# Prologue of the GNN kernel: first groups gather from x directly, with the setup of node ids, counts and zeros spread over engines

A Trainium2 kernel in raw Bass, reviewed for correctness before it was run.

## The reference

~~~python
import numpy as np
import jax
import jax.numpy as jnp
def _softmax(x, axis=-1):
    return jax.nn.softmax(x, axis=axis)
def _gelu(x):
    return jax.nn.gelu(x, approximate=True)
def _silu(x):
    return jax.nn.silu(x)
def _sigmoid(x):
    return jax.nn.sigmoid(x)
def _layernorm(x, axis=-1, eps=1e-05):
    m = jnp.mean(x, axis=axis, keepdims=True)
    v = jnp.var(x, axis=axis, keepdims=True)
    return (x - m) / jnp.sqrt(v + eps)
def _scatter_add(tgt, idx, src, axis=0):
    return tgt.at[idx].add(src)
def _segment_sum(src, seg, n):
    return jax.ops.segment_sum(src, seg, n)
kernel_name = 'mk_gnn_resnorm_d1_gnn_r8_602edb'
def setup_inputs(seed: int=0):
    np.random.seed(seed)
    _w = jnp.asarray
    def _rec_inputs():
        import jax
        import jax.numpy as jnp
        _gk = jax.random.key(seed)
        x = -0.0003713 + 1 * jax.random.normal(jax.random.fold_in(_gk, 1), (6250, 128), jnp.float32)
        _s = jax.random.randint(jax.random.fold_in(_gk, 2), (50000,), 0, 6250, jnp.int32)
        _d = jax.random.randint(jax.random.fold_in(_gk, 3), (50000,), 0, 6250, jnp.int32)
        _loop = jnp.arange(6250, dtype=jnp.int32)
        src = jnp.concatenate([_s, _d, _loop])
        dst = jnp.concatenate([_d, _s, _loop])
        _o = jnp.argsort(dst, stable=True)
        src = src[_o]
        dst = dst[_o]
        edge_attr_64 = 0.000102155 + 1.00015 * jax.random.normal(jax.random.fold_in(_gk, 11), (106250, 64), jnp.float32)
        edge_weight = jax.random.uniform(jax.random.fold_in(_gk, 13), (106250,), jnp.float32, 0.0, 0.999999)
        return (x, src, dst, edge_attr_64, edge_weight)
    x, src, dst, edge_attr_64, edge_weight = _rec_inputs()
    def _L0_gnn_setup():
        import jax, jax.numpy as jnp
        import numpy as np
        N_NODES = 12500
        N_EDGES = 62500
        IN_CH = 128
        EDGE_CH = 64
        def _glorot(key, shape):
            fan_in, fan_out = (shape[0], shape[1])
            lim = (6.0 / (fan_in + fan_out)) ** 0.5
            return jax.random.uniform(key, shape, jnp.float32, -lim, lim)
        key = jax.random.key(seed)
        ks = jax.random.split(key, 14)
        x = jax.random.normal(ks[0], (N_NODES, IN_CH), jnp.float32)
        edge_index = jax.random.randint(ks[1], (2, N_EDGES), 0, N_NODES, jnp.int64)
        edge_attr = jax.random.normal(ks[2], (N_EDGES, EDGE_CH), jnp.float32)
        timestamps = jax.random.uniform(ks[3], (N_EDGES,), jnp.float32)
        We1 = _glorot(ks[4], (EDGE_CH, 2 * EDGE_CH))
        be1 = jnp.zeros((2 * EDGE_CH,), jnp.float32)
        We2 = _glorot(ks[5], (2 * EDGE_CH, IN_CH))
        be2 = jnp.zeros((IN_CH,), jnp.float32)
        Wt = _glorot(ks[6], (1, IN_CH))
        bt = jnp.zeros((IN_CH,), jnp.float32)
        Wn1 = _glorot(ks[7], (2 * IN_CH, IN_CH))
        bn1 = jnp.zeros((IN_CH,), jnp.float32)
        Wn2 = _glorot(ks[8], (IN_CH, IN_CH))
        bn2 = jnp.zeros((IN_CH,), jnp.float32)
        return {'x': x, 'edge_index': edge_index, 'edge_attr': edge_attr, 'timestamps': timestamps, 'We1': We1, 'be1': be1, 'We2': We2, 'be2': be2, 'Wt': Wt, 'bt': bt, 'Wn1': Wn1, 'bn1': bn1, 'Wn2': Wn2, 'bn2': bn2}
    _L0_gnn_all = _L0_gnn_setup()
    _L0_gnn_in = {k: v for k, v in _L0_gnn_all.items() if k in ('We1', 'be1', 'We2', 'be2', 'Wt', 'bt', 'Wn1', 'bn1', 'Wn2', 'bn2')}
    del _L0_gnn_all
    return {'x': x, 'src': src, 'dst': dst, 'edge_attr_64': edge_attr_64, 'edge_weight': edge_weight, 'L0_gnn_We1': _L0_gnn_in['We1'], 'L0_gnn_be1': _L0_gnn_in['be1'], 'L0_gnn_We2': _L0_gnn_in['We2'], 'L0_gnn_be2': _L0_gnn_in['be2'], 'L0_gnn_Wt': _L0_gnn_in['Wt'], 'L0_gnn_bt': _L0_gnn_in['bt'], 'L0_gnn_Wn1': _L0_gnn_in['Wn1'], 'L0_gnn_bn1': _L0_gnn_in['bn1'], 'L0_gnn_Wn2': _L0_gnn_in['Wn2'], 'L0_gnn_bn2': _L0_gnn_in['bn2']}
def reference(x, src, dst, edge_attr_64, edge_weight, L0_gnn_We1, L0_gnn_be1, L0_gnn_We2, L0_gnn_be2, L0_gnn_Wt, L0_gnn_bt, L0_gnn_Wn1, L0_gnn_bn1, L0_gnn_Wn2, L0_gnn_bn2):
    import jax
    import jax.numpy as jnp
    def _L0_gnn_ref(x, edge_index, edge_attr, timestamps, We1, be1, We2, be2, Wt, bt, Wn1, bn1, Wn2, bn2):
        import jax, jax.numpy as jnp
        import numpy as np
        N_NODES = 12500
        N_EDGES = 62500
        IN_CH = 128
        EDGE_CH = 64
        def _glorot(key, shape):
            fan_in, fan_out = (shape[0], shape[1])
            lim = (6.0 / (fan_in + fan_out)) ** 0.5
            return jax.random.uniform(key, shape, jnp.float32, -lim, lim)
        ts = timestamps[:, None]
        ef = jax.nn.relu(edge_attr @ We1 + be1) @ We2 + be2
        tw = jax.nn.sigmoid(ts @ Wt + bt)
        ef = ef * tw
        row, col = (edge_index[0], edge_index[1])
        combined = jnp.concatenate([x[row], ef], axis=1)
        msg = jax.nn.relu(combined @ Wn1 + bn1) @ Wn2 + bn2
        out = jax.ops.segment_sum(msg, col, num_segments=x.shape[0])
        return out + x
    edge_index = jnp.stack([src, dst])
    x = _layernorm(x + _L0_gnn_ref(x, edge_index, edge_attr_64, edge_weight, L0_gnn_We1, L0_gnn_be1, L0_gnn_We2, L0_gnn_be2, L0_gnn_Wt, L0_gnn_bt, L0_gnn_Wn1, L0_gnn_bn1, L0_gnn_Wn2, L0_gnn_bn2), axis=-1)
    return x
_drawn_inputs = setup_inputs
def setup_inputs(seed=0):
    import zlib
    import numpy as np
    out = dict(_drawn_inputs(seed))
    spreads = {'L0_gnn_be1': (0.0, 0.1),
     'L0_gnn_be2': (0.0, 0.1),
     'L0_gnn_bt': (0.0, 0.678),
     'L0_gnn_bn1': (0.0, 0.1),
     'L0_gnn_bn2': (0.0, 0.1)}
    factors = {'edge_weight': 8.0, 'L0_gnn_Wt': 7.903}
    for name, (base, spread) in spreads.items():
        noise = np.random.default_rng([zlib.crc32(name.encode()), seed]).standard_normal(out[name].shape)
        drawn = base * np.exp(spread * noise) if base else spread * noise
        out[name] = jnp.asarray(drawn.astype(out[name].dtype))
    for name, factor in factors.items():
        out[name] = (out[name] * factor).astype(out[name].dtype)
    return out
~~~

## The kernel before

This version passed the check below.

~~~python
from contextlib import ExitStack
import concourse.bass as bass
from concourse import mybir
ALU = mybir.AluOpType
ACT = mybir.ActivationFunctionType
AX_X = mybir.AxisListType.X
F32 = mybir.dt.float32
BF16 = mybir.dt.bfloat16
I32 = mybir.dt.int32
DVE_ENGINE = mybir.EngineType.DVE
PE_ENGINE = mybir.EngineType.PE
P = 128
TILES = 4
GE = TILES * P
N_WEIGHTS = 11
SG = 4
SE = SG * GE
W = 64
EPS = 1e-5
NT = 125
BT = 4
XCH = 10
PARTS = 3
ORDER = [0, 2, 1, 3]
def gnn_kernel(nc, x, src, dst, edge_attr, edge_weight, We1, be1, We2, be2, Wt, bt, Wn1, bn1, Wn2, bn2, out):
    N, C = x.shape
    E, F = edge_attr.shape
    SUPERS = 1 + E // SE
    G = SUPERS * SG
    SHARED = SUPERS * SE - E
    BODY = 2 * SG
    TURNS = SUPERS // 2
    ROWS = [P, G - P]
    NTILES = N // NT
    BLOCKS = [(t, min(BT, NTILES - t)) for t in range(0, NTILES, BT)]
    CHUNKS = NTILES // XCH
    assert C == P and F == 64 and E % SE and SUPERS % 2 == 0 and P < G <= 2 * P
    assert N % NT == 0 and NTILES % XCH == 0 and 0 < SHARED <= GE
    table = nc.dram_tensor("node_table", (N, C), F32).ap()
    t_parts = nc.dram_tensor("t_parts", (PARTS, G, GE), BF16).ap()
    spans_dram = nc.dram_tensor("spans_dram", (G, 2), I32).ap()
    with ExitStack() as ctx:
        def sb(name, shape, dt=F32):
            return ctx.enter_context(nc.sbuf_tensor(name, shape, dt))
        def psum(name, shape):
            return ctx.enter_context(nc.psum_tensor(name, shape, F32))
        def sem(name):
            return ctx.enter_context(nc.semaphore(name))
        ident = sb("ident", [P, P])
        ones_parts = sb("ones_parts", [PARTS, P], BF16)
        node_ids = sb("node_ids", [P, N + W])
        we1 = sb("we1", [P, C])
        we2 = sb("we2", [P, C])
        wn1 = sb("wn1", [P, 2, C])
        wn2 = sb("wn2", [P, C])
        be1_c, be2_c, wt_c, bt_c = (sb(n, [P, 1]) for n in ("be1_c", "be2_c", "wt_c", "bt_c"))
        bn1_all = sb("bn1_all", [P, C])
        bn2_all = sb("bn2_all", [P, C])
        x_sb = sb("x_sb", [NT, NTILES, C])
        table_sb = sb("table_sb", [NT, 3, BT, C])
        sums = sb("sums", [P, N + W])
        counts = sb("counts", [P, N + W])
        stats = sb("stats", [NT, NTILES, 6])
        mean_var = sb("mean_var", [NT, NTILES, 2])
        std, rstd, shift = (sb(n, [NT, NTILES]) for n in ("std", "rstd", "shift"))
        eps_c = sb("eps_c", [P, 1])
        src_rows = sb("src_rows", [P, 2, GE], I32)
        dst_rows = sb("dst_rows", [P, 2, GE], I32)
        t_split = sb("t_split", [P, 2, PARTS, GE], BF16)
        span_f = sb("span_f", [P, 2, 2])
        span_i = sb("span_i", [P, 2, 2], I32)
        src_e = sb("src_e", [P, G + BODY, TILES])
        dst_e = sb("dst_e", [P, G, TILES])
        spans = sb("spans", [1, G, 2], I32)
        widths = sb("widths", [1, G])
        widest = sb("widest", [1, SUPERS], I32)
        ea = [sb(f"ea{i}", [P, SG, TILES * F]) for i in range(2)]
        tp = [sb(f"tp{i}", [PARTS, SG, GE], BF16) for i in range(2)]
        idx = [sb(f"idx{i}", [P, SG * TILES], I32) for i in range(2)]
        eaT = sb("eaT", [P, 2, 2, P])
        h1 = sb("h1", [P, 2, 2, GE // 2])
        tw = sb("tw", [P, 2, GE])
        efw = sb("efw", [P, 2, GE])
        gathered = sb("gathered", [P, BODY, GE])
        pre = sb("pre", [P, 2, GE])
        h = sb("h", [P, BODY, GE])
        onehot = sb("onehot", [P, 2, TILES, W])
        onehot_more = sb("onehot_more", [P, TILES, W])
        hits = sb("hits", [P, 2, W])
        hits_more = sb("hits_more", [P, W])
        ids_f = h[:, 0:4, :].rearrange("p (a b) e -> p a b e", a=2)
        t_left = h[:, 4:6, :]
        t_rows = h[:, 6:8, :]
        xT = efw[:, :, :].rearrange("p b (t n) -> p b t n", t=BT)
        psT = psum("psT", [P, 2, P])
        psH = psum("psH", [P, 2, 512])
        psB = psum("psB", [P, GE])
        psE = psum("psE", [P, GE])
        psM = psum("psM", [P, GE])
        psA = psum("psA", [P, 512])
        psX = psum("psX", [P, 512])
        banks = [psE, psM]
        weights_in, src_in, dst_in, t_in = (sem(n) for n in ("weights_in", "src_in", "dst_in", "t_in"))
        x_in = [sem(f"x_in{i}") for i in range(CHUNKS)]
        table_out = [sem(f"table_out{i}") for i in range(3)]
        t_out, span_out, spans_in = sem("t_out"), sem("span_out"), sem("spans_in")
        edges_in = [sem(f"edges_in{i}") for i in range(2)]
        gather_in = [sem(f"gather_in{i}") for i in range(BODY)]
        y_out = sem("y_out")
        ident_ready, ones_ready, node_ids_ready, tables_zero = (
            sem(n) for n in ("ident_ready", "ones_ready", "node_ids_ready", "tables_zero"))
        xT_ps, xT_ready, table_ps, table_ready = (sem(n) for n in ("xT_ps", "xT_ready", "table_ps", "table_ready"))
        src_cast, dst_cast, dst_masked = sem("src_cast"), sem("dst_cast"), sem("dst_masked")
        ids_ps, src_e_ready, dst_e_ready = sem("ids_ps"), sem("src_e_ready"), sem("dst_e_ready")
        split_step, span_found, span_ready, spans_ready = (
            sem(n) for n in ("split_step", "span_found", "span_ready", "spans_ready"))
        idx_ready = sem("idx_ready")
        eaT_ps, eaT_ready, h1_ps, h1_ready = (sem(n) for n in ("eaT_ps", "eaT_ready", "h1_ps", "h1_ready"))
        t_ps, tw_ready, ef_ps, efw_ready = (sem(n) for n in ("t_ps", "tw_ready", "ef_ps", "efw_ready"))
        msg_ps, pre_ready, h_ready = (sem(n) for n in ("msg_ps", "pre_ready", "h_ready"))
        onehot_ready, hits_ready, counts_added = (sem(n) for n in ("onehot_ready", "hits_ready", "counts_added"))
        sum_ps, sums_added = sem("sum_ps"), sem("sums_added")
        more_onehot, more_hits, more_counted, more_sum, more_added = (
            sem(n) for n in ("more_onehot", "more_hits", "more_counted", "more_sum", "more_added"))
        y_ps, y_ready, stats_ready, moments_ready = (sem(n) for n in ("y_ps", "y_ready", "stats_ready", "moments_ready"))
        std_ready, rstd_ready, shift_ready, y_done = (sem(n) for n in ("std_ready", "rstd_ready", "shift_ready", "y_done"))
        block = ctx.enter_context(nc.Block())
        x_tiles = x.rearrange("(t n) c -> n t c", n=NT)
        out_tiles = out.rearrange("(t n) c -> n t c", n=NT)
        table_tiles = table.rearrange("(t n) c -> n t c", n=NT)
        def wait(eng, semaphore, value):
            if not (isinstance(value, int) and value <= 0):
                eng.wait_ge(semaphore, value)
        def live(i, k, lag):
            return not isinstance(i, int) or (k >= lag if i == 0 else k < lag)
        def main_loop(eng, step, depth):
            for k in range(BODY):
                step(0, k)
            with eng.Fori(1, TURNS) as i:
                for k in range(BODY):
                    step(i, k)
            for k in range(depth):
                step(TURNS, k)
        def span_of(engine, g):
            return (nc.values_load(spans[0:1, bass.ds(g, 1), 0], engines=(engine,), min_val=0, max_val=N - 1),
                    nc.values_load(spans[0:1, bass.ds(g, 1), 1], engines=(engine,), min_val=0, max_val=N - 1))
        def least_of(engine, g):
            return nc.values_load(spans[0:1, bass.ds(g, 1), 0], engines=(engine,), min_val=0, max_val=N - 1)
        def by_group(a):
            return [a[E - SE:E].rearrange("(g e) -> g e", e=GE),
                    a[0:(P - SG) * GE].rearrange("(g e) -> g e", e=GE),
                    a[(P - SG) * GE:(G - SG) * GE].rearrange("(g e) -> g e", e=GE)]
        @block.sync
        def _(sp):
            def load_rows(tile, a, landed):
                last, first, second = by_group(a)
                sp.dma_start(tile[0:SG, 0, :], last).then_inc(landed, 16)
                sp.dma_start(tile[SG:P, 0, :], first).then_inc(landed, 16)
                sp.dma_start(tile[0:ROWS[1], 1, :], second).then_inc(landed, 16)
            load_rows(src_rows, src, src_in)
            for c in range(CHUNKS):
                sp.dma_start(x_sb[:, c * XCH:(c + 1) * XCH, :],
                             x_tiles[:, c * XCH:(c + 1) * XCH, :]).then_inc(x_in[c], 16)
                if c == 0:
                    load_rows(dst_rows, dst, dst_in)
                if c == 1:
                    load_rows(t_rows, edge_weight, t_in)
            sp.wait_ge(span_ready, 2)
            for b in range(2):
                sp.dma_start(spans_dram[b * P:b * P + ROWS[b], :], span_i[0:ROWS[b], b, :]).then_inc(span_out, 16)
            sp.wait_ge(span_out, 32)
            sp.dma_start(spans[:, :, :], spans_dram.rearrange("(a g) k -> a g k", a=1)).then_inc(spans_in, 16)
            sp.wait_ge(split_step, 12)
            for b in range(2):
                sp.dma_start(t_parts[:, b * P:b * P + ROWS[b], :].rearrange("k g e -> g k e"),
                             t_split[0:ROWS[b], b, :, :]).then_inc(t_out, 16)
            def load_super(m, slot, start):
                if not isinstance(m, int):
                    sp.wait_ge(eaT_ps, (m - 1) * SG)
                    sp.wait_ge(t_ps, (m - 1) * SG)
                sp.dma_start(ea[slot][:, :, :],
                             edge_attr[bass.ds(start, SE), :].rearrange("(g p j) f -> p g (j f)", p=P, j=TILES))\
                    .then_inc(edges_in[slot], 16)
                if isinstance(m, int) and m == 0:
                    sp.wait_ge(t_out, 32)
                sp.dma_start(tp[slot][:, :, :], t_parts[:, bass.ds(m * SG, SG), :]).then_inc(edges_in[slot], 16)
            load_super(0, 0, E - SE)
            load_super(1, 1, 0)
            with sp.Fori(1, TURNS) as i:
                load_super(i * 2, 0, i * (2 * SE) - SE)
                load_super(i * 2 + 1, 1, i * (2 * SE))
            for c in range(CHUNKS):
                sp.wait_ge(y_done, (c + 1) * XCH)
                sp.dma_start(out_tiles[:, c * XCH:(c + 1) * XCH, :],
                             x_sb[:, c * XCH:(c + 1) * XCH, :]).then_inc(y_out, 16)
            sp.wait_ge(y_out, 16 * CHUNKS)
        @block.gpsimd
        def _(pool):
            pool.memset(ident[:, :], 0.0).then_inc(ident_ready, 1)
            pool.wait_ge(ident_ready, 1)
            pool.affine_select(out=ident[:, :], in_=ident[:, :], compare_op=ALU.not_equal, fill=1.0,
                               base=0, pattern=[[-1, P]], channel_multiplier=1).then_inc(ident_ready, 1)
            pool.memset(ones_parts[:, :], 1.0).then_inc(ones_ready, 1)
            pool.memset(eps_c[:, :], EPS).then_inc(ones_ready, 1)
            pool.iota(node_ids[:, :], pattern=[[1, N + W]], base=0, channel_multiplier=0,
                      allow_small_or_imprecise_dtypes=True).then_inc(node_ids_ready, 1)
            pool.memset(sums[:, :], 0.0).then_inc(tables_zero, 1)
            pool.memset(counts[:, :], 0.0).then_inc(tables_zero, 1)
            for r in range(3):
                pool.wait_ge(table_out[r], 16 * len(BLOCKS[r::3]))
            def gather_super(m, slot):
                pool.wait_ge(idx_ready, m + 1)
                pool.nop(nofuse=True)
                for q in range(SG):
                    place = slot * SG + q
                    if not isinstance(m, int):
                        pool.wait_ge(pre_ready, (m - 2) * SG + (q + 1))
                        pool.nop(nofuse=True)
                    for t in range(TILES):
                        n = q * TILES + t
                        pool.indirect_dma_start(
                            gathered[:, place, t * C:(t + 1) * C], None, table,
                            bass.IndirectOffsetOnAxis(idx[slot][:, n:n + 1], 0)).then_inc(gather_in[place], 16)
            gather_super(0, 0)
            gather_super(1, 1)
            with pool.Fori(1, TURNS) as i:
                gather_super(i * 2, 0)
                gather_super(i * 2 + 1, 1)
        @block.scalar
        def _(act):
            col, row = "(c a) -> c a", "(a c) -> a c"
            loads = [(wn1[:, :, :], Wn1.rearrange("(a k) c -> k a c", k=P)),
                     (bn1_all[:, :], bn1.rearrange(row, a=1).to_broadcast([P, C])),
                     (we1[0:F, :], We1), (we1[F:2 * F, :], We1), (we2[:, :], We2),
                     (be1_c[:, :], be1.rearrange(col, a=1)), (be2_c[:, :], be2.rearrange(col, a=1)),
                     (bt_c[:, :], bt.rearrange(col, a=1)), (wt_c[:, :], Wt.rearrange("a c -> c a")),
                     (wn2[:, :], Wn2), (bn2_all[:, :], bn2.rearrange(row, a=1).to_broadcast([P, C]))]
            assert len(loads) == N_WEIGHTS
            for to, of in loads:
                act.dma_start(to, of).then_inc(weights_in, 16)
            def store_table(b):
                t0, n = BLOCKS[b]
                act.wait_ge(table_ready, b + 1)
                act.dma_start(table_tiles[:, t0:t0 + n, :], table_sb[:, b % 3, 0:n, :])\
                    .then_inc(table_out[b % 3], 16)
            for b, (t0, n) in enumerate(BLOCKS):
                act.wait_ge(xT_ps, b + 1)
                if b >= 2:
                    act.wait_ge(table_ps, b - 1)
                nc.scalar.activation(xT[:, b % 2, 0:n, 0:NT],
                                     psH[:, b % 2, :].rearrange("p (t n) -> p t n", t=BT)[:, 0:n, 0:NT],
                                     ACT.Copy).then_inc(xT_ready, 1)
                if b >= 1:
                    store_table(b - 1)
            store_table(len(BLOCKS) - 1)
            act.wait_ge(weights_in, 16 * N_WEIGHTS)
            def step(i, k):
                if live(i, k, 0) and not (isinstance(i, int) and i == TURNS):
                    g = i * BODY + k
                    act.wait_ge(eaT_ps, g + 1)
                    wait(act, h1_ps, g - 1)
                    nc.scalar.activation(eaT[:, k % 2, :, :], psT[:, :, :], ACT.Copy).then_inc(eaT_ready, 1)
                if live(i, k, 1):
                    g = i * BODY + (k - 1)
                    act.wait_ge(h1_ps, g + 1)
                    wait(act, ef_ps, g - 1)
                    nc.scalar.activation(h1[:, (k - 1) % 2, :, :], psH[:, :, 0:GE // 2], ACT.Relu,
                                         bias=be1_c[:, :]).then_inc(h1_ready, 1)
                    act.wait_ge(t_ps, g + 1)
                    wait(act, efw_ready, g - 1)
                    nc.scalar.activation(tw[:, (k - 1) % 2, :], psB[:, :], ACT.Sigmoid, bias=bt_c[:, :],
                                         scale=wt_c[:, :]).then_inc(tw_ready, 1)
                if live(i, k, 3):
                    g = i * BODY + (k - 3)
                    act.wait_ge(pre_ready, g + 1)
                    if (k - 3) % SG == 0:
                        wait(act, sum_ps, g - SG)
                    nc.scalar.activation(h[:, (k - 3) % BODY, :], pre[:, (k - 3) % 2, :], ACT.Relu).then_inc(h_ready, 1)
            act.wait_ge(split_step, 12)
            act.wait_ge(ids_ps, 4)
            main_loop(act, step, 3)
            def normalize(b):
                t0, n = BLOCKS[b]
                act.wait_ge(shift_ready, b + 1)
                for t in range(t0, t0 + n):
                    nc.scalar.activation(x_sb[:, t, :], x_sb[:, t, :], ACT.Identity, bias=shift[:, t:t + 1],
                                         scale=rstd[:, t:t + 1]).then_inc(y_done, 1)
            act.wait_ge(ones_ready, 2)
            for b, (t0, n) in enumerate(BLOCKS):
                act.wait_ge(moments_ready, (t0 + n))
                nc.scalar.activation(std[:, t0:t0 + n], mean_var[:, t0:t0 + n, 1], ACT.Sqrt,
                                     bias=eps_c[0:NT, :]).then_inc(std_ready, 1)
                if b >= 1:
                    normalize(b - 1)
            normalize(len(BLOCKS) - 1)
        @block.tensor
        def _(pe):
            def transpose_ids(a, b, bank):
                rows = ids_f[0:ROWS[b], a, b, :].rearrange("g (p j) -> g j p", j=TILES)
                for q, j in enumerate(ORDER):
                    mm = nc.tensor.transpose(bank[:, q * P:q * P + ROWS[b]], rows[:, j, :],
                                             ident[0:ROWS[b], 0:ROWS[b]])
                mm.then_inc(ids_ps, 1)
            pe.wait_ge(ident_ready, 2)
            pe.wait_ge(src_cast, 2)
            transpose_ids(0, 0, psX)
            transpose_ids(0, 1, psA)
            def transpose_x(b):
                t0, n = BLOCKS[b]
                for c in range(t0 // XCH, (t0 + n - 1) // XCH + 1):
                    pe.wait_ge(x_in[c], 16)
                if b >= 2:
                    pe.wait_ge(xT_ready, b - 1)
                for q in range(n):
                    mm = nc.tensor.transpose(psH[:, b % 2, q * P:q * P + NT], x_sb[:, t0 + q, :], ident[0:NT, 0:NT])
                mm.then_inc(xT_ps, 1)
            def multiply_x(b):
                t0, n = BLOCKS[b]
                pe.wait_ge(xT_ready, b + 1)
                if b >= 2:
                    pe.wait_ge(table_ready, b - 1)
                for q in range(n):
                    mm = nc.tensor.matmul(banks[b % 2][0:NT, q * P:(q + 1) * P], xT[:, b % 2, q, 0:NT], wn1[:, 0, :],
                                          start=True, stop=True)
                mm.then_inc(table_ps, 1)
            transpose_x(0)
            pe.wait_ge(weights_in, 16 * N_WEIGHTS)
            for b in range(len(BLOCKS)):
                if b + 1 < len(BLOCKS):
                    transpose_x(b + 1)
                multiply_x(b)
            pe.wait_ge(dst_masked, 1)
            for b, bank in enumerate((psX, psA)):
                pe.wait_ge(src_e_ready, b + 1)
                transpose_ids(1, b, bank)
            windows = pe.alloc_register("pe_windows")
            pe.reg_mov(windows, 0)
            def more_windows(m, g, place):
                wide = nc.values_load(widest[0:1, bass.ds(m, 1)], engines=(PE_ENGINE,), min_val=0, max_val=N - 1)
                with pe.If(wide >= W):
                    wait(pe, sums_added, g)
                    for q in range(SG):
                        lo, hi = span_of(PE_ENGINE, m * SG + q)
                        with pe.If(hi - lo >= W):
                            with pe.Fori(lo + W, hi + 1, W):
                                pe.reg_add(windows, windows, 1)
                                n = pe.snap(windows, min_val=1)
                                pe.wait_ge(more_onehot, n)
                                for t in range(TILES):
                                    mm = nc.tensor.matmul(psA[:, 0:W], h[:, place + q, t * C:(t + 1) * C],
                                                          onehot_more[:, t, :], start=(t == 0), stop=(t == TILES - 1))
                                mm.then_inc(more_sum, 1)
                                pe.wait_ge(more_added, n)
            def step(i, k):
                if live(i, k, 0) and not (isinstance(i, int) and i == TURNS):
                    g = i * BODY + k
                    if k % SG == 0:
                        pe.wait_ge(edges_in[k // SG], i * 32 + 32)
                    wait(pe, eaT_ready, g)
                    for a in range(2):
                        mm = nc.tensor.transpose(psT[:, a, :], ea[k // SG][:, k % SG, a * P:(a + 1) * P], ident[:, :])
                    mm.then_inc(eaT_ps, 1)
                if live(i, k, 1):
                    g = i * BODY + (k - 1)
                    pe.wait_ge(eaT_ready, g + 1)
                    wait(pe, h1_ready, g)
                    for a in range(2):
                        mm = nc.tensor.matmul(psH[:, a, 0:GE // 2], we1[a * F:(a + 1) * F, :],
                                              eaT[a * F:(a + 1) * F, (k - 1) % 2, :, :], start=True, stop=True)
                    mm.then_inc(h1_ps, 1)
                    wait(pe, tw_ready, g)
                    nc.tensor.matmul(psB[:, :], ones_parts[:, :], tp[(k - 1) // SG % 2][:, (k - 1) % SG, :],
                                     start=True, stop=True).then_inc(t_ps, 1)
                if live(i, k, 2):
                    g = i * BODY + (k - 2)
                    pe.wait_ge(h1_ready, g + 1)
                    wait(pe, efw_ready, g)
                    nc.tensor.matmul(psE[:, :], we2[:, :], h1[:, (k - 2) % 2, :, :], start=True, stop=True)\
                        .then_inc(ef_ps, 1)
                if live(i, k, 3):
                    g = i * BODY + (k - 3)
                    pe.wait_ge(efw_ready, g + 1)
                    wait(pe, pre_ready, g)
                    for t in range(TILES):
                        mm = nc.tensor.matmul(psM[:, t * P:(t + 1) * P], efw[:, (k - 3) % 2, t * P:(t + 1) * P],
                                              wn1[:, 1, :], start=True, stop=True)
                    mm.then_inc(msg_ps, 1)
                if live(i, k, 4):
                    g = i * BODY + (k - 4)
                    pe.wait_ge(h_ready, g + 1)
                    if k % SG == SG - 1:
                        more_windows(i * 2 + (k - 4) // SG, g, (k - 4) // SG % 2 * SG)
                    pe.wait_ge(onehot_ready, g + 1)
                    wait(pe, sums_added, g)
                    for t in range(TILES):
                        mm = nc.tensor.matmul(psA[:, 0:W], h[:, (k - 4) % BODY, t * C:(t + 1) * C],
                                              onehot[:, (k - 4) % 2, t, :], start=(t == 0), stop=(t == TILES - 1))
                    mm.then_inc(sum_ps, 1)
            pe.wait_ge(dst_e_ready, 2)
            pe.wait_ge(table_ready, len(BLOCKS))
            pe.wait_ge(spans_ready, 2)
            pe.wait_ge(ones_ready, 1)
            main_loop(pe, step, 4)
            pe.wait_ge(sums_added, G)
            pe.wait_ge(counts_added, G)
            for b, (t0, n) in enumerate(BLOCKS):
                if b >= 2:
                    pe.wait_ge(y_ready, b - 1)
                for q in range(n):
                    at = slice((t0 + q) * NT, (t0 + q + 1) * NT)
                    rows = banks[b % 2][0:NT, q * P:(q + 1) * P]
                    nc.tensor.matmul(rows, sums[:, at], wn2[:, :], start=True, stop=False)
                    mm = nc.tensor.matmul(rows, counts[:, at], bn2_all[:, :], start=False, stop=True)
                mm.then_inc(y_ps, 1)
        @block.vector
        def _(dve):
            for a, rows, landed, cast in ((0, src_rows, src_in, src_cast), (1, dst_rows, dst_in, dst_cast)):
                dve.wait_ge(landed, 48)
                for b in range(2):
                    nc.vector.tensor_copy(ids_f[0:ROWS[b], a, b, :], rows[0:ROWS[b], b, :]).then_inc(cast, 1)
            nc.vector.memset(src_e[:, G:G + BODY, :], 0.0)
            def spread(ids, b, bank, ready):
                nc.vector.tensor_copy(ids[:, b * P:b * P + ROWS[b], :].rearrange("p g q -> p q g"),
                                      bank[:, :].rearrange("p (q g) -> p q g", q=TILES)[:, :, 0:ROWS[b]])\
                    .then_inc(ready, 1)
            def stage_indices(m, slot):
                nc.vector.tensor_copy(idx[slot][:, :], src_e[:, bass.ds(m * SG, SG), :].rearrange("p g q -> p (g q)"))\
                    .then_inc(idx_ready, 1)
            for b, bank in enumerate((psX, psA)):
                dve.wait_ge(ids_ps, b + 1)
                spread(src_e, b, bank, src_e_ready)
            dve.wait_ge(src_e_ready, 2)
            stage_indices(0, 0)
            stage_indices(1, 1)
            dve.wait_ge(dst_cast, 2)
            for b in range(2):
                for n, op in enumerate((ALU.min, ALU.max)):
                    nc.vector.tensor_reduce(span_f[0:ROWS[b], b, n:n + 1], ids_f[0:ROWS[b], 1, b, :], AX_X, op)\
                        .then_inc(span_found, 1)
            dve.wait_ge(span_found, 4)
            for b in range(2):
                nc.vector.tensor_copy(span_i[0:ROWS[b], b, :], span_f[0:ROWS[b], b, :]).then_inc(span_ready, 1)
            nc.vector.memset(ids_f[0:1, 1, 0, 0:SHARED], -1.0).then_inc(dst_masked, 1)
            dve.wait_ge(t_in, 48)
            def split_t(s):
                b, part = s % 2, s // 2
                R = ROWS[b]
                left = t_left[0:R, b, :]
                if s >= 2:
                    dve.wait_ge(split_step, s - 1)
                if part == 0:
                    ins = nc.vector.tensor_copy(
                        left.rearrange("g (o i p) -> g o i p", o=2, i=2),
                        t_rows[0:R, b, :].rearrange("g (p i o) -> g o i p", i=2, o=2))
                elif part % 2:
                    ins = nc.vector.tensor_copy(t_split[0:R, b, part // 2, :], left)
                else:
                    ins = nc.vector.tensor_tensor(left, left, t_split[0:R, b, part // 2 - 1, :], ALU.subtract)
                ins.then_inc(split_step, 1)
            dve.wait_ge(weights_in, 16 * N_WEIGHTS)
            for b, (t0, n) in enumerate(BLOCKS):
                if b < 12:
                    split_t(b)
                dve.wait_ge(table_ps, b + 1)
                if b >= 3:
                    dve.wait_ge(table_out[b % 3], b // 3 * 16)
                nc.vector.tensor_tensor(table_sb[:, b % 3, 0:n, :],
                                        banks[b % 2][0:NT, 0:n * C].rearrange("p (t c) -> p t c", c=C),
                                        bn1_all[0:NT, :].rearrange("p (a c) -> p a c", a=1).to_broadcast([NT, n, C]),
                                        ALU.add).then_inc(table_ready, 1)
            for b, bank in enumerate((psX, psA)):
                dve.wait_ge(ids_ps, b + 3)
                spread(dst_e, b, bank, dst_e_ready)
            dve.wait_ge(spans_in, 16)
            nc.vector.tensor_tensor(widths[:, :], spans[:, :, 1], spans[:, :, 0], ALU.subtract).then_inc(spans_ready, 1)
            dve.wait_ge(spans_ready, 1)
            nc.vector.tensor_reduce(widest[:, :], widths[:, :].rearrange("a (m g) -> a m g", g=SG), AX_X, ALU.max)\
                .then_inc(spans_ready, 1)
            dve.wait_ge(dst_e_ready, 2)
            dve.wait_ge(node_ids_ready, 1)
            dve.wait_ge(tables_zero, 2)
            dve.wait_ge(spans_ready, 2)
            windows = dve.alloc_register("dve_windows")
            dve.reg_mov(windows, 0)
            def find_hits(to, lo, g):
                return nc.vector.tensor_tensor(
                    to, node_ids[:, bass.ds(lo, W)].rearrange("p (a w) -> p a w", a=1).to_broadcast([P, TILES, W]),
                    dst_e[:, bass.ds(g, 1), :].rearrange("p a t -> p (a t)").rearrange("p (t a) -> p t a", a=1)
                    .to_broadcast([P, TILES, W]), ALU.is_equal)
            def add_tiles(to, hot):
                return nc.vector.tensor_reduce(to, hot.rearrange("p t w -> p w t"), AX_X, ALU.add)
            def add_at(to, lo, what):
                at = to[:, bass.ds(lo, W)]
                return nc.vector.tensor_tensor(at, at, what, ALU.add)
            def more_windows(m, g, counted):
                wide = nc.values_load(widest[0:1, bass.ds(m, 1)], engines=(DVE_ENGINE,), min_val=0, max_val=N - 1)
                with dve.If(wide >= W):
                    wait(dve, sums_added, g)
                    wait(dve, counts_added, counted)
                    for q in range(SG):
                        lo, hi = span_of(DVE_ENGINE, m * SG + q)
                        with dve.If(hi - lo >= W):
                            with dve.Fori(lo + W, hi + 1, W) as at:
                                dve.reg_add(windows, windows, 1)
                                n = dve.snap(windows, min_val=1)
                                find_hits(onehot_more[:, :, :], at, m * SG + q).then_inc(more_onehot, 1)
                                dve.wait_ge(more_onehot, n)
                                add_tiles(hits_more[:, :], onehot_more[:, :, :]).then_inc(more_hits, 1)
                                dve.wait_ge(more_hits, n)
                                add_at(counts, at, hits_more[:, :]).then_inc(more_counted, 1)
                                dve.wait_ge(more_sum, n)
                                add_at(sums, at, psA[:, 0:W]).then_inc(more_added, 1)
                                dve.wait_ge(more_counted, n)
                                dve.wait_ge(more_added, n)
            least = {}
            def step(i, k):
                if live(i, k, 3):
                    g = i * BODY + (k - 3)
                    least[(k - 3) % BODY] = lo = least_of(DVE_ENGINE, g)
                    wait(dve, sum_ps, g - 1)
                    find_hits(onehot[:, (k - 3) % 2, :, :], lo, g).then_inc(onehot_ready, 1)
                if live(i, k, 2):
                    g = i * BODY + (k - 2)
                    dve.wait_ge(ef_ps, g + 1)
                    dve.wait_ge(tw_ready, g + 1)
                    wait(dve, msg_ps, g - 1)
                    nc.vector.scalar_tensor_tensor(efw[:, (k - 2) % 2, :], psE[:, :], be2_c[:, :], tw[:, (k - 2) % 2, :],
                                                   ALU.add, ALU.mult).then_inc(efw_ready, 1)
                if live(i, k, 3):
                    g = i * BODY + (k - 3)
                    dve.wait_ge(onehot_ready, g + 1)
                    add_tiles(hits[:, (k - 3) % 2, :], onehot[:, (k - 3) % 2, :, :]).then_inc(hits_ready, 1)
                    dve.wait_ge(msg_ps, g + 1)
                    place = (k - 3) % BODY
                    dve.wait_ge(gather_in[place], (i if k < 3 else i + 1) * (16 * TILES))
                    wait(dve, h_ready, g - 1)
                    nc.vector.tensor_tensor(pre[:, (k - 3) % 2, :], psM[:, :], gathered[:, place, :], ALU.add)\
                        .then_inc(pre_ready, 1)
                    if place % SG == SG - 1 and not (isinstance(i, int) and i == TURNS):
                        stage_indices(i * 2 + (k - 3) // SG + 2, place // SG)
                    dve.wait_ge(hits_ready, g + 1)
                    wait(dve, counts_added, g)
                    add_at(counts, lo, hits[:, (k - 3) % 2, :]).then_inc(counts_added, 1)
                if live(i, k, 4):
                    g = i * BODY + (k - 4)
                    if k % SG == SG - 1:
                        last = isinstance(i, int) and i == TURNS
                        more_windows(i * 2 + (k - 4) // SG, g, G if last else g + 2)
                    lo = least_of(DVE_ENGINE, g) if k == 0 or (k - 4) % BODY not in least else least[(k - 4) % BODY]
                    dve.wait_ge(sum_ps, g + 1)
                    wait(dve, sums_added, g)
                    add_at(sums, lo, psA[:, 0:W]).then_inc(sums_added, 1)
            main_loop(dve, step, 4)
            def rescale(b):
                t0, n = BLOCKS[b]
                at = slice(t0, t0 + n)
                dve.wait_ge(std_ready, b + 1)
                nc.vector.reciprocal(rstd[:, at], std[:, at]).then_inc(rstd_ready, 1)
                dve.wait_ge(rstd_ready, b + 1)
                nc.vector.scalar_tensor_tensor(shift[:, at], mean_var[:, at, 0], -1.0, rstd[:, at], ALU.mult, ALU.mult)\
                    .then_inc(shift_ready, 1)
            for b, (t0, n) in enumerate(BLOCKS):
                rows = x_sb[:, t0:t0 + n, :]
                dve.wait_ge(y_ps, b + 1)
                nc.vector.scalar_tensor_tensor(rows, rows, 2.0,
                                               banks[b % 2][0:NT, 0:n * C].rearrange("p (t c) -> p t c", c=C),
                                               ALU.mult, ALU.add).then_inc(y_ready, 1)
                dve.wait_ge(y_ready, b + 1)
                for t in range(t0, t0 + n):
                    nc.vector.bn_stats(stats[:, t, :], x_sb[:, t, :]).then_inc(stats_ready, 1)
                for t in range(t0, t0 + n):
                    dve.wait_ge(stats_ready, t + 1)
                    nc.vector.bn_aggr(mean_var[:, t, :], stats[:, t, :]).then_inc(moments_ready, 1)
                if b >= 1:
                    rescale(b - 1)
            rescale(len(BLOCKS) - 1)
_INS = ['x', 'src', 'dst', 'edge_attr_64', 'edge_weight', 'L0_gnn_We1', 'L0_gnn_be1', 'L0_gnn_We2', 'L0_gnn_be2',
        'L0_gnn_Wt', 'L0_gnn_bt', 'L0_gnn_Wn1', 'L0_gnn_bn1', 'L0_gnn_Wn2', 'L0_gnn_bn2']
_OUT = ((6250, 128), 'float32')
def kernel(**inputs):
    import numpy as _np
    import concourse.bacc as _bacc
    from concourse import mybir as _mybir
    from concourse.bass_utils import run_bass_kernel_spmd as _run
    nc = _bacc.Bacc("TRN2", target_bir_lowering=False, num_devices=1)
    arrays, args = {}, []
    for name in _INS:
        a = _np.ascontiguousarray(inputs[name])
        arrays[f"in_{name}"] = a
        args.append(nc.dram_tensor(f"in_{name}", a.shape, _mybir.dt.from_np(a.dtype), kind="ExternalInput").ap())
    shape, dtype = _OUT
    args.append(nc.dram_tensor("out_y", shape, _mybir.dt.from_np(_np.dtype(dtype)), kind="ExternalOutput").ap())
    gnn_kernel(nc, *args)
    r = _run(nc, [arrays], core_ids=[0])
    return r.results[0]["out_y"]
~~~

## The change

The gathers of the first super-steps used to wait until the whole node table (x·Wn1 + bn1) had reached DRAM. The first RAW = 5 groups now gather raw rows of x. PE transposes them through psX, ACT copies them to xgT, PE accumulates xgT·Wn1[top] onto the edge term in psM, and DVE adds bn1 in place of the gathered table row. To free Pool earlier, the iota covers only 128 ids and DVE doubles the rest, while ACT zeroes `counts` in slices during the table phase.

~~~diff
--- before.py
+++ after.py
@@ -29,12 +29,14 @@
     G = SUPERS * SG
     SHARED = SUPERS * SE - E
     BODY = 2 * SG
     TURNS = SUPERS // 2
+    RAW = BODY - 3
     ROWS = [P, G - P]
     NTILES = N // NT
     BLOCKS = [(t, min(BT, NTILES - t)) for t in range(0, NTILES, BT)]
     CHUNKS = NTILES // XCH
+    ZERO = -(-(N + W) // len(BLOCKS))
     assert C == P and F == 64 and E % SE and SUPERS % 2 == 0 and P < G <= 2 * P
     assert N % NT == 0 and NTILES % XCH == 0 and 0 < SHARED <= GE
     table = nc.dram_tensor("node_table", (N, C), F32).ap()
     t_parts = nc.dram_tensor("t_parts", (PARTS, G, GE), BF16).ap()
@@ -59,8 +61,9 @@
         x_sb = sb("x_sb", [NT, NTILES, C])
         table_sb = sb("table_sb", [NT, 3, BT, C])
         sums = sb("sums", [P, N + W])
         counts = sb("counts", [P, N + W])
+        zero_c = sb("zero_c", [P, 1])
         stats = sb("stats", [NT, NTILES, 6])
         mean_var = sb("mean_var", [NT, NTILES, 2])
         std, rstd, shift = (sb(n, [NT, NTILES]) for n in ("std", "rstd", "shift"))
         eps_c = sb("eps_c", [P, 1])
@@ -81,8 +84,9 @@
         h1 = sb("h1", [P, 2, 2, GE // 2])
         tw = sb("tw", [P, 2, GE])
         efw = sb("efw", [P, 2, GE])
         gathered = sb("gathered", [P, BODY, GE])
+        xgT = sb("xgT", [P, GE])
         pre = sb("pre", [P, 2, GE])
         h = sb("h", [P, BODY, GE])
         onehot = sb("onehot", [P, 2, TILES, W])
         onehot_more = sb("onehot_more", [P, TILES, W])
@@ -108,8 +112,9 @@
         gather_in = [sem(f"gather_in{i}") for i in range(BODY)]
         y_out = sem("y_out")
         ident_ready, ones_ready, node_ids_ready, tables_zero = (
             sem(n) for n in ("ident_ready", "ones_ready", "node_ids_ready", "tables_zero"))
+        xg_ps, xgT_ready = sem("xg_ps"), sem("xgT_ready")
         xT_ps, xT_ready, table_ps, table_ready = (sem(n) for n in ("xT_ps", "xT_ready", "table_ps", "table_ready"))
         src_cast, dst_cast, dst_masked = sem("src_cast"), sem("dst_cast"), sem("dst_masked")
         ids_ps, src_e_ready, dst_e_ready = sem("ids_ps"), sem("src_e_ready"), sem("dst_e_ready")
         split_step, span_found, span_ready, spans_ready = (
@@ -132,8 +137,10 @@
             if not (isinstance(value, int) and value <= 0):
                 eng.wait_ge(semaphore, value)
         def live(i, k, lag):
             return not isinstance(i, int) or (k >= lag if i == 0 else k < lag)
+        def raw(i, g):
+            return isinstance(i, int) and i == 0 and 0 <= g < RAW
         def main_loop(eng, step, depth):
             for k in range(BODY):
                 step(0, k)
             with eng.Fori(1, TURNS) as i:
@@ -199,34 +206,38 @@
             pool.memset(ident[:, :], 0.0).then_inc(ident_ready, 1)
             pool.wait_ge(ident_ready, 1)
             pool.affine_select(out=ident[:, :], in_=ident[:, :], compare_op=ALU.not_equal, fill=1.0,
                                base=0, pattern=[[-1, P]], channel_multiplier=1).then_inc(ident_ready, 1)
+            pool.iota(node_ids[:, 0:P], pattern=[[1, P]], base=0, channel_multiplier=0,
+                      allow_small_or_imprecise_dtypes=True).then_inc(node_ids_ready, 1)
             pool.memset(ones_parts[:, :], 1.0).then_inc(ones_ready, 1)
             pool.memset(eps_c[:, :], EPS).then_inc(ones_ready, 1)
-            pool.iota(node_ids[:, :], pattern=[[1, N + W]], base=0, channel_multiplier=0,
-                      allow_small_or_imprecise_dtypes=True).then_inc(node_ids_ready, 1)
+            pool.memset(zero_c[:, :], 0.0).then_inc(ones_ready, 1)
             pool.memset(sums[:, :], 0.0).then_inc(tables_zero, 1)
-            pool.memset(counts[:, :], 0.0).then_inc(tables_zero, 1)
-            for r in range(3):
-                pool.wait_ge(table_out[r], 16 * len(BLOCKS[r::3]))
-            def gather_super(m, slot):
-                pool.wait_ge(idx_ready, m + 1)
-                pool.nop(nofuse=True)
-                for q in range(SG):
-                    place = slot * SG + q
-                    if not isinstance(m, int):
+            def gather_group(slot, q, rows):
+                place = slot * SG + q
+                for n in range(q * TILES, (q + 1) * TILES):
+                    t = n - q * TILES
+                    pool.indirect_dma_start(
+                        gathered[:, place, t * C:(t + 1) * C], None, rows,
+                        bass.IndirectOffsetOnAxis(idx[slot][:, n:n + 1], 0)).then_inc(gather_in[place], 16)
+            for place in range(BODY):
+                slot, q = place // SG, place % SG
+                if q == 0:
+                    pool.wait_ge(idx_ready, slot + 1)
+                if place == RAW:
+                    for r in range(3):
+                        pool.wait_ge(table_out[r], 16 * len(BLOCKS[r::3]))
+                gather_group(slot, q, x if place < RAW else table)
+            with pool.Fori(1, TURNS) as i:
+                for slot in range(2):
+                    m = i * 2 + slot
+                    pool.wait_ge(idx_ready, m + 1)
+                    pool.nop(nofuse=True)
+                    for q in range(SG):
                         pool.wait_ge(pre_ready, (m - 2) * SG + (q + 1))
                         pool.nop(nofuse=True)
-                    for t in range(TILES):
-                        n = q * TILES + t
-                        pool.indirect_dma_start(
-                            gathered[:, place, t * C:(t + 1) * C], None, table,
-                            bass.IndirectOffsetOnAxis(idx[slot][:, n:n + 1], 0)).then_inc(gather_in[place], 16)
-            gather_super(0, 0)
-            gather_super(1, 1)
-            with pool.Fori(1, TURNS) as i:
-                gather_super(i * 2, 0)
-                gather_super(i * 2 + 1, 1)
+                        gather_group(slot, q, table)
         @block.scalar
         def _(act):
             col, row = "(c a) -> c a", "(a c) -> a c"
             loads = [(wn1[:, :, :], Wn1.rearrange("(a k) c -> k a c", k=P)),
@@ -249,8 +260,13 @@
                     act.wait_ge(table_ps, b - 1)
                 nc.scalar.activation(xT[:, b % 2, 0:n, 0:NT],
                                      psH[:, b % 2, :].rearrange("p (t n) -> p t n", t=BT)[:, 0:n, 0:NT],
                                      ACT.Copy).then_inc(xT_ready, 1)
+                at = slice(b * ZERO, min(N + W, (b + 1) * ZERO))
+                if b == 0:
+                    act.wait_ge(ones_ready, 3)
+                nc.scalar.activation(counts[:, at], zero_c[:, :].to_broadcast([P, at.stop - at.start]), ACT.Copy)\
+                    .then_inc(tables_zero, 1)
                 if b >= 1:
                     store_table(b - 1)
             store_table(len(BLOCKS) - 1)
             act.wait_ge(weights_in, 16 * N_WEIGHTS)
@@ -269,8 +285,12 @@
                     act.wait_ge(t_ps, g + 1)
                     wait(act, efw_ready, g - 1)
                     nc.scalar.activation(tw[:, (k - 1) % 2, :], psB[:, :], ACT.Sigmoid, bias=bt_c[:, :],
                                          scale=wt_c[:, :]).then_inc(tw_ready, 1)
+                if raw(i, k - 2):
+                    act.wait_ge(xg_ps, k - 1)
+                    wait(act, msg_ps, k - 2)
+                    nc.scalar.activation(xgT[:, :], psX[:, :], ACT.Copy).then_inc(xgT_ready, 1)
                 if live(i, k, 3):
                     g = i * BODY + (k - 3)
                     act.wait_ge(pre_ready, g + 1)
                     if (k - 3) % SG == 0:
@@ -376,15 +396,28 @@
                     pe.wait_ge(h1_ready, g + 1)
                     wait(pe, efw_ready, g)
                     nc.tensor.matmul(psE[:, :], we2[:, :], h1[:, (k - 2) % 2, :, :], start=True, stop=True)\
                         .then_inc(ef_ps, 1)
+                if raw(i, k - 2):
+                    place = k - 2
+                    pe.wait_ge(gather_in[place], 16 * TILES)
+                    wait(pe, xgT_ready, place)
+                    for t in range(TILES):
+                        mm = nc.tensor.transpose(psX[:, t * P:(t + 1) * P], gathered[:, place, t * C:(t + 1) * C],
+                                                 ident[:, :])
+                    mm.then_inc(xg_ps, 1)
                 if live(i, k, 3):
                     g = i * BODY + (k - 3)
                     pe.wait_ge(efw_ready, g + 1)
                     wait(pe, pre_ready, g)
+                    if raw(i, k - 3):
+                        pe.wait_ge(xgT_ready, k - 2)
                     for t in range(TILES):
-                        mm = nc.tensor.matmul(psM[:, t * P:(t + 1) * P], efw[:, (k - 3) % 2, t * P:(t + 1) * P],
-                                              wn1[:, 1, :], start=True, stop=True)
+                        at = slice(t * P, (t + 1) * P)
+                        mm = nc.tensor.matmul(psM[:, at], efw[:, (k - 3) % 2, at], wn1[:, 1, :],
+                                              start=True, stop=not raw(i, k - 3))
+                        if raw(i, k - 3):
+                            mm = nc.tensor.matmul(psM[:, at], xgT[:, at], wn1[:, 0, :], start=False, stop=True)
                     mm.then_inc(msg_ps, 1)
                 if live(i, k, 4):
                     g = i * BODY + (k - 4)
                     pe.wait_ge(h_ready, g + 1)
@@ -467,8 +500,9 @@
                 nc.vector.tensor_tensor(table_sb[:, b % 3, 0:n, :],
                                         banks[b % 2][0:NT, 0:n * C].rearrange("p (t c) -> p t c", c=C),
                                         bn1_all[0:NT, :].rearrange("p (a c) -> p a c", a=1).to_broadcast([NT, n, C]),
                                         ALU.add).then_inc(table_ready, 1)
+            doublings = 0
             for b, bank in enumerate((psX, psA)):
                 dve.wait_ge(ids_ps, b + 3)
                 spread(dst_e, b, bank, dst_e_ready)
             dve.wait_ge(spans_in, 16)
@@ -476,10 +510,18 @@
             dve.wait_ge(spans_ready, 1)
             nc.vector.tensor_reduce(widest[:, :], widths[:, :].rearrange("a (m g) -> a m g", g=SG), AX_X, ALU.max)\
                 .then_inc(spans_ready, 1)
             dve.wait_ge(dst_e_ready, 2)
+            have = P
             dve.wait_ge(node_ids_ready, 1)
-            dve.wait_ge(tables_zero, 2)
+            while have < N + W:
+                more = min(have, N + W - have)
+                nc.vector.tensor_scalar(node_ids[:, have:have + more], node_ids[:, 0:more], float(have), None, ALU.add)\
+                    .then_inc(node_ids_ready, 1)
+                have += more
+                doublings += 1
+                dve.wait_ge(node_ids_ready, 1 + doublings)
+            dve.wait_ge(tables_zero, 1 + len(BLOCKS))
             dve.wait_ge(spans_ready, 2)
             windows = dve.alloc_register("dve_windows")
             dve.reg_mov(windows, 0)
             def find_hits(to, lo, g):
@@ -533,10 +575,15 @@
                     dve.wait_ge(msg_ps, g + 1)
                     place = (k - 3) % BODY
                     dve.wait_ge(gather_in[place], (i if k < 3 else i + 1) * (16 * TILES))
                     wait(dve, h_ready, g - 1)
-                    nc.vector.tensor_tensor(pre[:, (k - 3) % 2, :], psM[:, :], gathered[:, place, :], ALU.add)\
-                        .then_inc(pre_ready, 1)
+                    tiled = "p (t c) -> p t c"
+                    if raw(i, k - 3):
+                        rest = bn1_all[:, :].rearrange("p (a c) -> p a c", a=1).to_broadcast([P, TILES, C])
+                    else:
+                        rest = gathered[:, place, :].rearrange(tiled, c=C)
+                    nc.vector.tensor_tensor(pre[:, (k - 3) % 2, :].rearrange(tiled, c=C),
+                                            psM[:, :].rearrange(tiled, c=C), rest, ALU.add).then_inc(pre_ready, 1)
                     if place % SG == SG - 1 and not (isinstance(i, int) and i == TURNS):
                         stage_indices(i * 2 + (k - 3) // SG + 2, place // SG)
                     dve.wait_ge(hits_ready, g + 1)
                     wait(dve, counts_added, g)
~~~

## The check

The check is the build for the chip, then a run in the instruction-level simulator with its race detector on. The run must end, and the outputs must be finite and agree with the reference within bounds. The ways it can end:

A. it passes
B. a data race: two accesses to the same memory (SBUF, PSUM or DRAM) that nothing orders, a PSUM bank conflict among them
C. a semaphore race: a wait that different increments can meet, or an increment or clear that is not ordered with a wait and can change what the wait sees
D. deadlock or hang: instructions wait on each other for ever, whether the build finds the cycle, the simulator stops, or the run times out
E. NaN or inf turns up in an output or on the way
F. wrong values: finite, but they differ from the reference by more than the check allows
G. a read of memory that was never written or still holds another tile's data, or an access out of bounds
H. the build refuses the kernel: no space, an operand or instruction that the hardware rules do not allow, or a check of the builder such as low-precision accumulation
I. the chip stops the program with an error

## The review, before the run

Sizes: SUPERS = 52, G = 208, BODY = 8, TURNS = 26, RAW = 5, 13 blocks, N + W = 6314, ZERO = 486.

**Space.** With each SBUF tensor rounded to 32 bytes, the sum is about 211,940 bytes per partition, including the new `xgT` (2048) and `zero_c`. About 208 KiB (212,992) is usable. It fits, with roughly 1 KB left. PSUM stays at eight banks, because `psX` already existed.

**psX.** Its last earlier reader is DVE's `spread(dst_e, 0, psX)`. PE passes `pe.wait_ge(dst_e_ready, 2)` before the main loop, so the first transpose is ordered. Each later transpose waits `wait(pe, xgT_ready, place)`, meaning ACT has copied the previous one. ACT reads after `act.wait_ge(xg_ps, k - 1)`, and k - 1 = place + 1. No other engine uses this bank in the loop.

**xgT (one buffer).** ACT rewrites it after `wait(act, msg_ps, k - 2)`, so the matmuls of group place-1 have finished. PE reads after `pe.wait_ge(xgT_ready, k - 2)` with g = k - 3, which is g + 1. Over k = 2..6 and k = 3..7, both semaphores run 1 to 5 and match.

**Deadlock.** In step k, PE's transposes and message matmul need only ACT and DVE work of steps up to k-1: xgT_ready k-2, efw_ready k-2, pre_ready k-3. ACT's copy in step k needs `msg_ps` from PE step k. DVE's `pre` in step k needs `h_ready` k-4, from ACT step k-2. No cycle forms. Pool's `table_out` wait stands behind `zero_c` and the first five gathers, so ACT's `ones_ready` 3 cannot be held up by it.

**gathered.** PE waits `gather_in[place]` at 64, which is four DMAs of 16. Pool overwrites a place only after `pre_ready`. That follows transpose → xg_ps → xgT_ready → msg_ps → pre_ready, so PE's new read is covered. DVE's counts per place are unchanged. Places 5 to 7 still wait for all three `table_out` totals.

**psM accumulation.** For each t the pair `start=True, stop=not raw(...)` then `start=False, stop=True` is adjacent. The next t's start clears the bank's bits only after the previous pair is complete, and the PSUM page says a clear leaves data alone.

**Layout.** Column t·128+p of `xgT` is edge p of tile t, the same order as `efw`. The ORDER permutation is already in `src_e`. `wn1[:, 0, :]` is the half that `multiply_x` uses. `bn1_all` is added once, and the table path does not run for these groups. At i = 1, k = 0 the group is 5, gathered from the table, so the switch agrees on all engines.

**counts.** The slices end at min(6314, 13·486 = 6318), so all columns are written. `tables_zero` gets 1 from Pool and 13 from ACT. DVE waits for the full 14, so no subset of increments can satisfy it.

**node_ids.** 128, 256, 512, 1024, 2048, 4096, then 2218 more. Source and destination are disjoint, each pass is waited for, and the values are exact in fp32. Pool's increment must precede DVE's own, because DVE waits for 1 first.

**ones_ready.** The three increments come from Pool in program order; the waits at 1, 2 and 3 each match.

**idx.** Pool waits 1 before slot 0 and 2 before slot 1. DVE restages a slot only after all four of that slot's gathers were waited for. x and the table have the same shape and dtype, so indices stay in bounds.

**Least trust.** The static gathers lost the `pool.nop(nofuse=True)` after their waits. These waits are constants, and ACT issues a DMA straight after a constant wait in `store_table`. The loop, with register values, keeps its nops. The thin SBUF margin is the second place.

Chances: A 87%, B 3%, C 2%, D 2%, E 0.5%, F 2%, G 1%, H 2%, I 0.5%.

Forecast: A.

## The result

The version passed the check.

## Which parts matter

Each of these was run through the same check:

- the change without its part at lines 380 to 386 (from `if live(i, k, 3):`) of the kernel before: deadlocked ("DeadlockException: Deadlock detected! / simulate(): machine quiescent with 10 timeline(s) still parked — deadlock: /   core 0 I-1022: parked on DeviceAcquire { device: Engine { engine: PE, component: WAIT_STAGE }, role: OTHER, parts: DeviceParts { mask: 65535, mode: 0 } }")
- the change without its part at lines 471 to 538 (from `for b, bank in enumerate((psX, psA)):`) of the kernel before: read memory that it had not written, or went out of bounds ("RuntimeError: Attempt to read data for sbuf tensor node_ids (id: 8) accessed memory that's uninitialized")

## Why

The version passed with the race detector on. With N = 6250, W = 64 and E = 106250 there are 208 groups in 26 turns of 8, 13 blocks, and RAW = 5.

**The new chain.** In a static step k, PE transposes the rows of group k-2 into `psX` and increments `xg_ps`. ACT waits `act.wait_ge(xg_ps, k - 1)`, which is that group's count, then copies to `xgT`. PE's message matmul for group k-3 waits `pe.wait_ge(xgT_ready, k - 2)`, which is served by ACT's copy of the step before. ACT's rewrite of `xgT` waits `wait(act, msg_ps, k - 2)`, so the matmuls that read the previous group are finished. PE's rewrite of `psX` waits `wait(pe, xgT_ready, place)`. Within PE's step the transposes stand before the message matmul, and the ACT copy that the matmul needs is the one of the step before, so the chain closes no cycle.

A run shows that this chain carries the prologue. Without PE's part, the only increment of `xg_ps` is gone. In code order, ACT's step 2 makes its third `eaT` copy, then the h1 and tw work of group 1, and then reaches the `xg_ps` wait for 1, where it stays. By the counts, PE, in its later block, goes on until step 4, where `wait(pe, eaT_ready, g)` needs 4 and has 3. So PE waits for ACT, and ACT waits for an increment that no engine issues. The tool reported a deadlock with PE among the parked timelines. It does not name the semaphore.

**node_ids.** Pool's iota now writes only 128 columns. DVE doubles them to 6314, with a wait after each pass. Groups 0 to 3 hold the last 2048 edges of a list sorted by destination, so the first window starts far beyond column 128. The run without DVE's part failed with "Attempt to read data for sbuf tensor node_ids (id: 8) accessed memory that's uninitialized". That part also holds the raised `tables_zero` wait and the `bn1_all` add. The early stop hides what their absence would do.

**counts.** Thirteen slices of at most 486 columns cover all 6314. `tables_zero` receives 1 from Pool and 13 from ACT, and DVE waits for `1 + len(BLOCKS)`, the full total. By the counts, the old wait for 2 would be met by Pool's increment and one slice, so it would not by itself order all of ACT's zeroing before DVE's `add_at` (not run alone).

**RAW = BODY - 3.** Group 5's message matmul on PE and its `pre` add on DVE come in turn 1, step 0, where `raw` is false. Pool switches to `table` at the same place. With 6, group 5 would bring raw rows of x into an add that expects table rows, giving wrong values (not run).

**psM.** Each column slice gets `start=True` and at once its `start=False` partner. The Trainium skill's page on PSUM says that a start clears the bank's written bits and leaves the data. The next slice's start therefore harms no finished pair. On a chip, issuing all four starts first would have cleared the bits of the first three before their second matmul, which would then overwrite (not run).

**gathered.** PE's new read precedes `pre_ready` through `xg_ps`, `xgT_ready` and `msg_ps`, and Pool's reuse of a place waits on `pre_ready`.

The runs do not isolate single waits, the dropped `pool.nop(nofuse=True)` in the static gathers, or the psX and xgT guards. Those rest on the code and on the clean pass.

## On a chip

A pass in the simulator does not show that the earlier gathers and the split zeroing save time on a chip; no timing is shown. It also leaves open whether the static gathers behave the same on a chip without the `nop` that the loop keeps after its waits. On that nothing is shown.

## The review in hindsight

The review forecast A and was right. The step that decided it was counting both directions of the new handoff: "Over k = 2..6 and k = 3..7, both semaphores run 1 to 5 and match". With it went the deadlock argument that the ACT and DVE work which PE's transposes and message matmul of step k need comes from earlier steps. The run without PE's part shows that the kernel deadlocks when PE's side of that handoff is missing.

It also checked that DVE waits for all 14 increments of `tables_zero`, that the doublings fill all 6314 columns, and that the switch from x to the table falls on the same group on Pool, PE and DVE.

It put least trust in the missing `nop` and the SBUF margin of about 1 KB. The build accepted the allocation and the simulator ran the static gathers, so both were fair doubts that came to nothing here. No real flaw shows.

## What to carry to other kernels

When a prologue gains a stage between two engines, write down each new semaphore's value per step on both sides and check that every wait is met by an increment whose own waits do not lead back to it; with the producer removed, this kernel deadlocked. When one engine's full initialisation is cut to a seed that another engine extends, check that the extension covers every index that is read and is ordered before the first read, since the first window may lie far from the seed. When two accumulation groups, each with its own start, share a PSUM bank and a quadrant and both results are still to be read, check that their columns are disjoint and that each finishes before the next one starts, because the start clears the written bits of the bank and not its data, as the PSUM page states.
